# A change to a kernel

A Trainium2 kernel in raw Bass. Each change is traced through the code before it is run; then its result is given, and at the end why.

## The inputs

From the reference program:

~~~python
kernel_name = 'mk_adaln_d1_jaxref_r4_19ba95'
~~~

The reference program's inputs, by name, type and shape:

~~~text
L0_attn_u: float32 [2, 2048, 512]
L0_attn_W_in: float32 [2320, 512]
L0_attn_W_conv: float32 [1280, 1, 4]
L0_attn_b_conv: float32 [1280]
L0_attn_dt_bias: float32 [16]
L0_attn_A_log: float32 [16]
L0_attn_Dp: float32 [16]
L0_attn_norm_w: float32 [1024]
L0_attn_W_out: float32 [512, 1024]
L0_ffn_wq_gate: int32 [1408, 512]
L0_ffn_s_gate: float32 [1408]
L0_ffn_wq_up: int32 [1408, 512]
L0_ffn_s_up: float32 [1408]
L0_ffn_wq_down: int32 [512, 1408]
L0_ffn_s_down: float32 [512]
L0_c: float32 [2, 512]
L0_wmod: float32 [512, 3072]
~~~

## The kernel

This version passes the check below. Parts that the changes do not touch are left out, as marked.

~~~python
from contextlib import ExitStack
import concourse.bass as bass
from concourse import mybir
F32 = mybir.dt.float32
FR = mybir.dt.float32r
I32 = mybir.dt.int32
ALU = mybir.AluOpType
ACT = mybir.ActivationFunctionType
AX_X = mybir.AxisListType.X
P = 128
EPS = 1e-5
FLOOR = 0.25
# ... lines 13 to 20 left out
def wait(eng, sem, n, per, c):
    v = count(n, per, c)
    if v > 0:
        eng.wait_ge(sem, v)
# ... lines 25 to 33 left out
def spread_gate(nc, dve, out, cols, done):
    nc.vector.tensor_copy(out, cols.unsqueeze(2).broadcast_to([P, out.shape[1], P])).then_inc(done, 1)
class Setup:
    ROWS = 3
    def __init__(self, nc, T, A, sem):
        self.nc, self.T, self.A = nc, T, A
        KD = T.D // P
        Z, X0 = T.DI - T.ZQ, T.DI + T.H
        self.c_in, self.param_in, self.row_in, self.wout_in = (
            sem(s) for s in ("c_in", "param_in", "row_in", "wout_in"))
        self.mod_in = [[sem(f"mod_in{s}_{half}") for half in range(2)] for s in range(6)]
        self.silu_c_done, self.mod_done, self.mod_read, self.cols_done, self.cols_read = (
            sem(s) for s in ("silu_c_done", "mod_done", "mod_read", "cols_done", "cols_read"))
        self.gate_step, self.spread_done, self.rows_done, self.rows_read = (
# ... lines 48 to 54 stand in the diff
        self.stage = [(block(flat(A.siluz), KD, T.ZQ + T.H), 0, KD, Z, X0),
                      (block(flat(A.raw), KD, 5 * P), 0, KD, X0, X0 + 5 * P),
                      (block(flat(A.xc[1]), KD, 5 * P), 0, KD, X0 + 5 * P, X0 + 10 * P),
                      (block(A.S[0], 2, 4 * P), 0, 2, 0, 4 * P),
                      (block(A.S[1], 2, 4 * P), 2, 4, 0, 4 * P),
                      (block(A.yt, KD, Z - 4 * P), 0, KD, 4 * P, Z)]
        self.win_in = [sem(f"win_in{i}") for i in range(len(self.stage))]
        self.wm = [block(flat(t), KD, T.D) for t in (A.L[0], A.L[1], A.L[0], A.L[1], A.Wo, A.xc[1])]
        self.mod_bank = [A.psum[5 + s % 2][0:2, :] for s in range(6)]
        self.mod_rows = [flat(A.gT)[0:2, :], A.XD[0:2, 0:T.D]]
        self.cols = [A.psum[7][:, 2 * KD * s:2 * KD * (s + 1)].rearrange("p (k b) -> p k b", b=2) for s in range(6)]
        self.gates = {2: A.gate1c, 5: T.gate2c}
        self.wo_stage = [A.ob[:], A.xr[:], A.yt[:, 0:T.D], A.yt[:, T.D:2 * T.D]]
        self.prow, self.wrow = flat(A.Gm)[:, 0:P], A.X[:, 0:4 * P]
        self.turned = A.psum[4]
    def load_params(self, act):
        T, A = self.T, self.A
        r = 0
        for src in (T.bconv, T.normw, T.sgate_in, T.sup_in, T.sdown):
            m = src.shape[0] // P
            act.dma_start(self.prow[r:r + m, :], src.rearrange("(m p) -> m p", p=P)).then_inc(self.param_in, 16)
# ... lines 76 to 82 stand in the diff
        nc, T, A = self.nc, self.T, self.A
        KH = T.DI // P // 2
        w_mod = T.wmod.rearrange("(k p) (s n) -> s p k n", p=P, s=6)
        w_in = T.winT.rearrange("(k p) n -> p k n", p=P)
        def section(s):
            for half in range(2):
                k = slice(2 * half, 2 * half + 2)
                sp.dma_start(self.wm[s][:, k, :], w_mod[s][:, k, :]).then_inc(self.mod_in[s][half], 16)
        def win(i):
            buf, k0, k1, n0, n1 = self.stage[i]
            sp.dma_start(buf, w_in[:, k0:k1, n0:n1]).then_inc(self.win_in[i], 16)
        with nc.allow_non_contiguous_dma(reason="columns of the condition"):
            sp.dma_start(A.cT[:], T.cT.rearrange("(k p) b -> p k b", p=P)).then_inc(self.c_in, 16)
        section(0)
# ... lines 97 to 113 left out
        nc, T, A = self.nc, self.T, self.A
# ... lines 115 to 137 left out
    def low(self, dve, i):
        A = self.A
        buf, k0, k1, n0, n1 = self.stage[i]
        dve.wait_ge(self.win_high, i + 1)
        self.nc.vector.tensor_tensor(A.Wlo[:, k0:k1, n0:n1], buf, A.Whi[:, k0:k1, n0:n1].bitcast(F32),
                                     ALU.subtract).then_inc(self.win_low, 1)
    def read_mod(self, act, s):
        act.wait_ge(self.mod_done, s + 1)
        if s >= 2:
            act.wait_ge(self.cols_done, s - 1)
        self.nc.scalar.activation(self.mod_rows[s % 2], self.mod_bank[s], ACT.Copy).then_inc(self.mod_read, 1)
    def scalar(self, act, evac_ln):
        nc, A = self.nc, self.A
        act.wait_ge(self.c_in, 16)
        nc.scalar.activation(A.sc[:], A.cT[:], ACT.Silu).then_inc(self.silu_c_done, 1)
        self.load_params(nc.scalar)
        self.read_mod(act, 0)
        self.read_mod(act, 1)
        self.high(act, 0)
        act.wait_ge(self.cols_read, 2)
        evac_ln()
# ... lines 159 to 165 stand in the diff
    def wout_hi(self, act):
        A = self.A
        act.wait_ge(self.wout_in, 16 * (len(self.wo_stage) + 1))
        for k, w in enumerate(self.wo_stage):
            self.nc.scalar.activation(A.Wohi[:, k, :], w, ACT.Identity, scale=A.normw[:, k:k + 1]) \
                .then_inc(self.wout_high, 1)
    def wout_scale(self, act):
        A, KH = self.A, len(self.wo_stage)
        for k in range(self.T.DI // P - KH):
            w = A.Wo[:, k, :]
            self.nc.scalar.activation(w, w, ACT.Identity, scale=A.normw[:, KH + k:KH + k + 1]) \
                .then_inc(self.wout_scaled, 1)
    def wout_lo(self, dve):
        A = self.A
        for k, w in enumerate(self.wo_stage):
            dve.wait_ge(self.wout_high, k + 1)
            self.nc.vector.scalar_tensor_tensor(A.Wolo[:, k, :], w, A.normw[:, k:k + 1],
                                                A.Wohi[:, k, :].bitcast(F32), ALU.mult, ALU.subtract) \
                .then_inc(self.wout_low, 1)
    def read_params(self, dve):
        nc, T, A = self.nc, self.T, self.A
        m, r = T.CD // P, T.params.shape[1]
        dve.wait_ge(self.param_turned, 1)
        nc.vector.tensor_copy(T.params[:], self.turned[:, 0:r]).then_inc(self.param_read, 1)
        nc.vector.tensor_copy(A.wconv[:, :, :].rearrange("p m k -> p k m"),
                              self.turned[:, r:r + 4 * m].rearrange("p (k m) -> p k m", m=m)) \
            .then_inc(self.param_read, 1)
    def vector(self, dve, stats, norm, split_h):
        stats()
        norm()
        self.vectors(dve, 0)
        self.vectors(dve, 1)
        self.low(dve, 0)
# ... lines 199 to 209 stand in the diff
        self.nc.vector.tensor_scalar(self.T.modc[:, i], self.cols[s], float(i % 2), None, ALU.add) \
            .then_inc(self.cols_read, 1)
    def gate(self, dve, s):
        nc, g, i = self.nc, self.gates[s], (2, 5).index(s)
        t = self.A.gtmp[i]
        dve.wait_ge(self.cols_done, s + 1)
        nc.vector.tensor_scalar(t[:], self.cols[s], 0.0, 2.0, ALU.is_ge, ALU.mult).then_inc(self.gate_step, 1)
        dve.wait_ge(self.gate_step, 4 * i + 1)
        nc.vector.tensor_scalar(t[:], t[:], -1.0, None, ALU.add).then_inc(self.gate_step, 1)
        dve.wait_ge(self.gate_step, 4 * i + 2)
        nc.vector.tensor_tensor(g[:], self.cols[s], t[:], ALU.mult).then_inc(self.gate_step, 1)
        dve.wait_ge(self.gate_step, 4 * i + 3)
        nc.vector.scalar_tensor_tensor(g[:], g[:], FLOOR, t[:], ALU.max, ALU.mult).then_inc(self.gate_step, 1)
        dve.wait_ge(self.gate_step, 4 * i + 4)
# ... lines 224 to 226 left out
    def scale_gate(self, dve):
        T, A = self.T, self.A
        self.nc.vector.tensor_tensor(T.gate2c[:], T.gate2c[:], A.sdown.unsqueeze(2).broadcast_to([P, T.D // P, 2]),
                                     ALU.mult).then_inc(self.gate_step, 1)
# ... lines 231 to 250 left out
        A = self.A
# ... lines 252 to 261 left out
        T, A = self.T, self.A
# ... lines 263 to 269 left out
    def gate_rows(self, pe):
        A = self.A
        for b in range(2):
            pe.wait_ge(self.spread_done, b + 1)
            pe.wait_ge(self.mod_read, 5 + b)
            for k in range(self.T.D // P):
                mm = self.nc.tensor.matmul(A.psum[5 + b][:, k * P:(k + 1) * P], A.gsp[b][:, k, :], A.ident[:],
                                           start=True, stop=True)
            mm.then_inc(self.rows_done, 1)
def mixer_stage(nc, T, A, ff, ctx):
    D, DI, H, HD = T.D, T.DI, T.H, T.HD
    KD, KI = D // P, DI // P
    KH = KI // 2
    MX = T.CD // P
# ... lines 284 to 289 stand in the diff
    X0 = DI + H
    ZQ = T.ZQ
    Z = DI - ZQ
    sem = lambda name: ctx.enter_context(nc.semaphore(name))
    setup = Setup(nc, T, A, sem)
    resid_in, cs_out = sem("resid_in"), sem("cs_out")
    wq_in, wq_out, widened, measured, top_step = (
        sem(s) for s in ("wq_in", "wq_out", "widened", "measured", "top_step"))
    ghi_done, glo_done = sem("ghi_done"), sem("glo_done")
    x_in, cs_in, x1_out = ([sem(f"{s}{c}") for c in range(NC)] for s in ("x_in", "cs_in", "x1_out"))
    cs_done, G_done = sem("cs_done"), sem("G_done")
    a_filled, a_emptied = sem("a_filled"), sem("a_emptied")
    t_filled, t_emptied = sem("t_filled"), sem("t_emptied")
    yoff_done, ydiag_done, state_done = sem("yoff_done"), sem("ydiag_done"), sem("state_done")
    silu_done, siluq_done, e3_done, edt_done, decay_done, sq_done = (
        sem(s) for s in ("silu_done", "siluq_done", "e3_done", "edt_done", "decay_done", "sq_done"))
# ... lines 306 to 313 stand in the diff
    accs, tps = A.psum[0:2], A.psum[2:4]
    small, yoff, ydiag, state = A.psum[4:8]
    x_d, x1_d = T.x, T.x1
    hT = (A.hThi, A.hTlo)
    h32 = A.XD[:, :].rearrange("p (k t) -> p k t", k=KD)
    Win = (A.Whi, A.Wlo)
    gT, Wo = (A.gThi, A.gTlo), (A.Wohi, A.Wolo)
    PARTS = ((0, 0), (0, 1), (1, 0))
    A_ORDER = [("zdt", 0), ("zdt", 1)] + [("m", m) for m in range(9)] + [("out", 0)] + \
              [("m", m) for m in range(9, MX)] + [("z", j) for j in range(4)] + [("out", 1)]
    T_ORDER = [("x", 0, 0), ("x", 0, 1), ("x", 0, 2), ("x", 1, 0), ("x", 1, 1), ("x", 1, 2),
               ("g", 0, 0), ("g", 0, 1), ("g", 1, 0), ("g", 1, 1), ("ln", 0), ("ln", 1)]
    def a_slot(n, key):
        if n == 0:
# ... lines 328 to 367 left out
    def _(sp):
# ... lines 369 to 398 left out
        def turn(n, b):
# ... lines 400 to 408 left out
            if has_own(n):
                load_wq(n, 0)
                wait(sp, sums_step, n, 3, 3)
                for c in range(NC):
                    wait(sp, cs_in[c], u, 16, 16)
                sp.dma_start(T.cs_d.rearrange("c h l -> (c h) l"), A.csT[:]).then_inc(cs_out, 16)
                wait(sp, cs_out, n, 16, 16)
            for c in range(NC):
                if n == 0:
                    sp.wait_ge(setup.mod_done, 3 + c)
                if has_own(n):
                    wait(sp, ydiag_done, u, 2 * NC, 2 * (c + 1))
                    sp.dma_start(A.L[c][:].rearrange("p h l -> p (h l)"),
                                 T.cs_d[c].rearrange("h l -> (h l)").rearrange("(a x) -> a x", a=1)
                                 .broadcast_to([P, H * P])).then_inc(cs_in[c], 16)
# ... lines 424 to 447 left out
    def _(pool):
        def rstd(n):
            for c in range(NC):
                wait(pool, stats_step, n, 2 * NC, 2 * (c + 1))
                wait(pool, normed, before(n), NC, c + 1)
                nc.gpsimd.tensor_scalar(A.rstd[:, c:c + 1], A.mv[c][:, 1:2], 1.0, EPS, ALU.mult, ALU.add) \
# ... lines 454 to 462 left out
        def times_D(n, u, c):
# ... lines 464 to 467 left out
            nc.gpsimd.tensor_tensor(A.XD[:].rearrange("p (h d) -> p h d", h=H),
                                    A.X[:].rearrange("p (h d) -> p h d", h=H),
                                    A.Drow[:].unsqueeze(2).broadcast_to([P, H, HD]), ALU.mult).then_inc(XD_done, 1)
        def inv_rms(n, u, c):
            if u != 0:
                r, off = a_slot(u, ("out", c))
                wait(pool, a_emptied, u, A_USES, off + r + 1)
            wait(pool, sq_done, u, NC, c + 1)
            nc.gpsimd.tensor_scalar(A.rs[:, c:c + 1], A.ssq[:, c:c + 1], 1.0 / DI, EPS, ALU.mult, ALU.add) \
                .then_inc(rs_step, 1)
            wait(pool, rs_step, u, 2 * NC, 2 * c + 1)
            nc.gpsimd.tensor_tensor(A.rs[:, c:c + 1], A.rs[:, c:c + 1], T.neg_half[:], ALU.pow).then_inc(rs_step, 1)
        def residual(n, u, b, c):
            a_wait(pool, a_emptied, n, ("out", c), 1)
            nc.gpsimd.tensor_tensor(A.ob[:], A.ob[:], T.gate_row[1 - b][:], ALU.mult).then_inc(out_step, 1)
            wait(pool, out_step, u, 2 * NC, 2 * c + 1)
            wait(pool, resid_in, u, NC * 16, (c + 1) * 16)
            nc.gpsimd.tensor_tensor(A.xr[:], A.ob[:], A.xr[:], ALU.add).then_inc(out_step, 1)
        def turn(n, b):
            u = before(n)
            own, bef, nxt = has_own(n), has_before(n), has_next(n)
            if bef:
                times_D(n, u, 0)
                times_D(n, u, 1)
                inv_rms(n, u, 0)
            rstd_next(n)
            if bef:
                residual(n, u, b, 0)
                inv_rms(n, u, 1)
                residual(n, u, b, 1)
        turns(lambda: setup.gpsimd(pool, lambda: rstd(0)), lambda: turn(0, 0), turn)
        turn(N, 0)
        ff.gpsimd(pool)
    @block.scalar
    def _(act):
        def evac_ln(n, b, turn_n):
            for j in range(2):
                ps = t_wait(act, t_filled, turn_n, ("ln", j), 1)
                if j == 0 and turn_n != -1:
                    wait(act, sq_done, before(turn_n), NC, NC)
                for q in range(2):
                    k = 2 * j + q
                    last = nc.scalar.activation(h32[:, k, :], ps[:, q * SC:(q + 1) * SC], ACT.Identity,
                                                bias=T.modc[:, 2 * (n == N), k, b:b + 1],
                                                scale=T.modc[:, 2 * (n == N) + 1, k, b:b + 1])
                last.then_inc(t_emptied, 1)
        def widen(n, s):
            wait(act, wq_in, wq_chunk(n, s), 16, 16)
            nc.scalar.activation(A.wst[:], A.wst[:].bitcast(I32), ACT.Copy, bias=-ZERO_POINT) \
# ... lines 517 to 533 left out
        def evac_tile(n, b, m):
            ps = a_wait(act, a_filled, n, ("m", m), 1)
            wait(act, tail_step, n, 2, 0)
            wait(act, yoff_done, before(n), 2 * NC, 0)
            nc.scalar.activation(A.raw[:, m, 3:3 + SC], ps[:, 0:SC], ACT.Copy)
            nc.scalar.activation(A.xc[b][:, m, :], ps[:, 0:SC], ACT.Identity, bias=A.bconv[:, m:m + 1],
                                 scale=A.wconv[:, m, 3:4]).then_inc(a_emptied, 1)
# ... lines 541 to 550 left out
        def evac_zdt(n, b, c):
# ... lines 552 to 555 left out
            nc.scalar.activation(A.zdt[b][:, c, :], ps[:, 0:ZQ + H], ACT.Copy).then_inc(a_emptied, 1)
# ... lines 557 to 560 left out
        def evac_x(n, u, c):
            for f in range(2):
                ps = t_wait(act, t_filled, n, ("x", c, f), 1)
                if f == 0:
                    wait(act, ydiag_done, u, 2 * NC, 2 * c)
                    wait(act, state_done, u, 2 * NC, 2 * c)
                    wait(act, Xdec_done, u, NC, c)
# ... lines 568 to 573 left out
        def evac_g(n, u, c):
            ps = t_wait(act, t_filled, n, ("g", c, 0), 1)
            if c:
                a_wait(act, a_filled, n, ("out", 0), 1)
            elif u != 0:
                a_wait(act, a_filled, u, ("out", 1), 1)
            nc.scalar.activation(A.gThi[:, :, :].rearrange("p k t -> p (k t)"), ps[:, 0:W], ACT.Copy) \
                .then_inc(ghi_done, 1)
            ps = t_wait(act, t_filled, n, ("g", c, 1), 1)
            wait(act, glo_done, u, NC, c + 1)
            nc.scalar.activation(A.gT[:, :, :].rearrange("p k t -> p (k t)"), ps[:, 0:W], ACT.Copy) \
                .then_inc(t_emptied, 2)
        def exp_sums(u):
            wait(act, sums_step, u, 3, 3)
# ... lines 588 to 598 stand in the diff
        def square(u, c):
            wait(act, gated, u, NC, c + 1)
            wait(act, rs_step, u, 2 * NC, 2 * c + 2 - 2 * NC)
            nc.scalar.activation(A.XD[:], A.yt[:], ACT.Square, accum_out=A.ssq[:, c:c + 1]).then_inc(sq_done, 1)
        def scale_out(n, u, c):
            ps = a_wait(act, a_filled, n, ("out", c), 1)
            wait(act, rs_step, u, 2 * NC, 2 * c + 2)
            wait(act, out_step, u, 2 * NC, 2 * c)
            nc.scalar.activation(A.ob[:], ps[:], ACT.Identity, scale=A.rs[:, c:c + 1]).then_inc(a_emptied, 1)
        def first():
            n, b = 0, 0
            setup.exp_A(act)
            setup.high(act, 2)
            evac_zdt(n, b, 0)
# ... lines 613 to 636 left out
            setup.read_mod(act, 5)
            widen(n, 0)
            evac_tile(n, b, 9)
            silu_tile(n, b, 5)
            setup.wout_scale(act)
            silu_z(n, 0)
            setup.wout_hi(act)
            setup.read_gate_row(act, 0)
            silu_tile(n, b, 6)
            silu_z(n, 1)
            measure(n, 0)
            silu_tile(n, b, 7)
            evac_ln(after(n), 1 - b, n)
            silu_z(n, 2)
# ... lines 651 to 663 stand in the diff
            own, bef, nxt = has_own(n), has_before(n), has_next(n)
            if own:
                evac_zdt(n, b, 0)
            if bef:
                evac_x(n, u, 0)
            if own:
                evac_zdt(n, b, 1)
                evac_tile(n, b, 0)
            if bef:
                evac_B(n, u, 0)
            if own:
                widen_extra(n)
                evac_tile(n, b, 1)
                evac_tile(n, b, 2)
# ... lines 678 to 705 left out
                measure(n, 0)
            if bef:
                evac_g(n, u, 1)
                square(u, 1)
            if own:
                silu_tile(n, b, 4)
                silu_tile(n, b, 5)
                silu_z(n, 2)
                silu_tile(n, b, 6)
                widen_second(n)
            if nxt:
                evac_ln(after(n), 1 - b, n)
            if own:
                silu_tile(n, b, 7)
# ... lines 720 to 734 stand in the diff
            evac_x(n, u, 0)
            ff.silu_gate(act, 0, 1)
            ff.silu_gate(act, 0, 2)
            evac_B(n, u, 0)
            ff.silu_gate(act, 0, 3)
            ff.silu_gate(act, 0, 4)
            evac_x(n, u, 1)
            evac_g(n, u, 0)
            ff.silu_gate(act, 0, 5)
            square(u, 0)
            ff.silu_gate(act, 0, 6)
            ff.silu_gate(act, 0, 7)
            scale_out(n, u, 0)
            evac_g(n, u, 1)
# ... lines 749 to 757 left out
    def _(dve):
# ... lines 759 to 766 left out
        def norm(n, turn_n, c):
            wait(dve, rstd_step, n, 2 * NC, 2 * c + 2)
            nc.vector.tensor_scalar(A.xl[c][:], A.xl[c][:], A.mv[c][:, 0:1], A.rstd[:, c:c + 1],
                                    ALU.subtract, ALU.mult).then_inc(normed, 1)
        def split_h(n, turn_n, c):
# ... lines 772 to 779 left out
            nc.vector.tensor_tensor(A.hTlo[:, :, s], h, A.hThi[:, :, s].bitcast(F32),
                                    ALU.subtract).then_inc(split, 1)
        def conv(n, b, m, j):
# ... lines 783 to 787 left out
            nc.vector.scalar_tensor_tensor(A.xc[b][:, m, :], A.raw[:, m, j:j + SC], A.wconv[:, m, j:j + 1],
                                           A.xc[b][:, m, :], ALU.mult, ALU.add).then_inc(done, 1)
        def tails(n, b):
# ... lines 791 to 794 left out
            wait(dve, tail_step, n, 2, 0)
            nc.vector.tensor_copy(A.tail[b][:], A.raw[:, :, SC:SC + 3]).then_inc(tail_step, 1)
            nc.vector.tensor_copy(A.raw[:, :, 0:3], A.tail[1 - b][:]).then_inc(tail_step, 1)
        sp0, sp1, sp2, sp3, sp4, sp5 = A.sp
        def dt_first(n, b):
            a_wait(dve, a_emptied, n, ("zdt", 1), 1)
            wait(dve, softplus_step, n, SP_STEPS, 0)
            nc.vector.tensor_tensor(sp0[:], A.zdt[b][:, :, ZQ:ZQ + H],
                                    A.dtb[:].unsqueeze(1).broadcast_to([P, NC, H]), ALU.add) \
                .then_inc(softplus_step, 1)
            wait(dve, softplus_step, n, SP_STEPS, 1)
            nc.vector.scalar_tensor_tensor(sp1[:], sp0[:], -1.0, sp0[:], ALU.mult, ALU.min) \
                .then_inc(softplus_step, 1)
        def softplus(n, s):
            if s == 0:
                wait(dve, edt_done, n, 1, 1)
                ins = nc.vector.tensor_scalar(sp2[:], sp1[:], 2.0, None, ALU.add)
            else:
                wait(dve, softplus_step, n, SP_STEPS, s + 2)
            if s == 1:
                ins = nc.vector.reciprocal(sp2[:], sp2[:])
            elif s == 2:
                ins = nc.vector.tensor_tensor(sp3[:], sp1[:], sp2[:], ALU.mult)
            elif s == 3:
                ins = nc.vector.tensor_tensor(sp4[:], sp3[:], sp3[:], ALU.mult)
            elif s == 4:
                ins = nc.vector.tensor_scalar(sp5[:], sp4[:], 1.0 / 15.0, None, ALU.mult)
            elif 5 <= s <= 10:
                ins = nc.vector.scalar_tensor_tensor(sp5[:], sp5[:], 1.0 / (23 - 2 * s), sp4[:], ALU.add, ALU.mult)
            elif s == 11:
                ins = nc.vector.scalar_tensor_tensor(sp5[:], sp5[:], 1.0, sp3[:], ALU.add, ALU.mult)
            elif s == 12:
                ins = nc.vector.tensor_scalar(sp0[:], sp0[:], 0.0, None, ALU.max)
# ... lines 828 to 854 stand in the diff
            nc.vector.tensor_tensor(A.Gm[:], small[:, 0:NC * P].rearrange("p (c l) -> p c l", c=NC),
                                    A.triu[:].unsqueeze(1).broadcast_to([P, NC, P]), ALU.mult).then_inc(G_masked, 1)
        def scores(u, c, f):
            if c == 0 and f == 0:
# ... lines 859 to 866 stand in the diff
        def heads(x, f):
            return x[:, f * W:(f + 1) * W].rearrange("p (h d) -> p h d", h=HH)
        def decay_X(n, u, c):
            t_wait(dve, t_emptied, n, ("x", c, 1), 1)
            wait(dve, e3_done, u, 1, 1)
            wait(dve, ydiag_done, u, 2 * NC, 2 * c + 2)
            wait(dve, XD_done, u, NC, c + 1)
            o = 2 * NC * H + c * H
            nc.vector.tensor_tensor(A.X[:].rearrange("p (h d) -> p h d", h=H),
                                    A.X[:].rearrange("p (h d) -> p h d", h=H),
                                    A.e3[:, o:o + H].unsqueeze(2).broadcast_to([P, H, HD]),
                                    ALU.mult).then_inc(Xdec_done, 1)
        def read_yoff(n, u, b, c, f):
            wait(dve, yoff_done, u, 2 * NC, 2 * c + f + 1)
            if f == 0:
# ... lines 882 to 886 left out
                wait(dve, e3_done, u, 1, 1)
                if u == 0 and c == 0:
                    dve.wait_ge(setup.const_step, 11)
            nc.vector.tensor_tensor(heads(A.yt, f), yoff[:, 0:W].rearrange("p (h d) -> p h d", h=HH), e3(0, c, f),
                                    ALU.mult).then_inc(yoff_read, 1)
        def decay_S(u, b, c, f):
            if u != N - 1 or c == 0:
                wait(dve, yoff_done, u, 2 * NC, 2 * c + f + 1)
                wait(dve, e3_done, u, 1, 1)
                nc.vector.tensor_tensor(heads(A.S[1 - b], f), heads(A.S[1 - b], f), e3(1, c, f),
                                        ALU.mult).then_inc(S_step, 1)
# ... lines 898 to 902 left out
        def gate(n, u, b, c):
# ... lines 904 to 908 left out
            nc.vector.tensor_tensor(A.yt[:, 0:Z], A.yt[:, 0:Z], A.siluz[:, c, :], ALU.mult).then_inc(gate_z, 1)
            wait(dve, siluq_done, u, 1, 1)
            nc.vector.tensor_tensor(A.yt[:, Z:], A.yt[:, Z:], A.zdt[1 - b][:, c, 0:ZQ], ALU.mult).then_inc(gated, 1)
# ... lines 912 to 917 left out
        def low_g(n, u, c):
            wait(dve, ghi_done, u, NC, c + 1)
            ps = t_wait(dve, t_filled, n, ("g", c, 0), 1)
            nc.vector.tensor_tensor(A.gTlo[:, :, :].rearrange("p k t -> p (k t)"), ps[:, 0:W],
                                    A.gThi[:, :, :].rearrange("p k t -> p (k t)").bitcast(F32),
                                    ALU.subtract).then_inc(glo_done, 1)
        def top_square(n):
            if n == N - 1:
                wait(dve, measured, NWQ, 1, 0)
                nc.vector.tensor_reduce(T.wtop[:], A.wsq[:], AX_X, ALU.max).then_inc(top_step, 1)
        def exact_flag(n):
            if n == N - 1:
                ff.vector_flag(dve)
                ff.vector_spread(dve)
        def prologue():
            setup.vector(dve, lambda: [stats(0, c) for c in range(NC)], lambda: [norm(0, -1, c) for c in range(NC)],
                         lambda: [split_h(0, -1, c) for c in range(NC)])
        def first():
            n, b = 0, 0
# ... lines 937 to 943 stand in the diff
            conv(n, b, 0, 1)
            conv(n, b, 0, 2)
            softplus(n, 0)
            conv(n, b, 2, 0)
            conv(n, b, 1, 0)
            conv(n, b, 2, 1)
            conv(n, b, 1, 1)
            softplus(n, 1)
            conv(n, b, 1, 2)
            conv(n, b, 2, 2)
            softplus(n, 2)
            setup.gate(dve, 2)
            softplus(n, 3)
            setup.low(dve, 4)
# ... lines 958 to 984 left out
            stats(after(n), 0)
            setup.spread(dve)
            stats(after(n), 1)
            conv(n, b, 8, 0)
            conv(n, b, 7, 1)
            conv(n, b, 7, 2)
            setup.vectors(dve, 4)
            conv(n, b, 9, 0)
            conv(n, b, 8, 1)
            norm(after(n), n, 0)
            conv(n, b, 9, 1)
            norm(after(n), n, 1)
            setup.gate(dve, 5)
            conv(n, b, 9, 2)
# ... lines 999 to 1008 stand in the diff
        def turn(n, b):
            u = before(n)
            own, bef, nxt = has_own(n), has_before(n), has_next(n)
            if bef:
                mask_G(u)
                scores(u, 0, 0)
                scores(u, 0, 1)
                read_yoff(n, u, b, 0, 0)
                decay_S(u, b, 0, 0)
                scores(u, 1, 0)
            if own:
                conv(n, b, 0, 0)
            if bef:
# ... lines 1022 to 1103 left out
                conv(n, b, 6, 2)
                conv(n, b, 7, 2)
            if bef:
                read_ydiag(n, u, 1, 1)
                gate(n, u, b, 1)
            if own:
                conv(n, b, 8, 0)
            if nxt:
                norm(after(n), n, 0)
                norm(after(n), n, 1)
            if own:
                top_square(n)
                conv(n, b, 9, 0)
                conv(n, b, 8, 1)
# ... lines 1118 to 1132 stand in the diff
            if own:
                tails(n, b)
            if nxt:
# ... lines 1136 to 1142 stand in the diff
            n, u, b = N, N - 1, 0
            mask_G(u)
            scores(u, 0, 0)
            scores(u, 0, 1)
            ff.read_rows(dve)
            read_yoff(n, u, b, 0, 0)
            decay_S(u, b, 0, 0)
            ff.hidden(dve, 0, 0)
            decay_S(u, b, 0, 1)
            read_ydiag(n, u, 0, 0)
            read_yoff(n, u, b, 0, 1)
            ff.hidden(dve, 0, 1)
            read_ydiag(n, u, 0, 1)
            decay_X(n, u, 0)
# ... lines 1157 to 1188 left out
    def _(pe):
# ... lines 1190 to 1200 left out
        def product(out, pairs, parts):
            last = len(pairs) * len(parts) - 1
            i = 0
            for wp, ap in parts:
                for lhs, rhs in pairs:
                    mm = nc.tensor.matmul(out, lhs(wp, ap), rhs(wp, ap), start=(i == 0), stop=(i == last))
                    i += 1
            return mm
        def project_zdt(n, c):
# ... lines 1210 to 1212 left out
            mm = product(ps[:, 0:ZQ + H],
                         [(lambda w, a, k=k: hT[a][:, k, s], lambda w, a, k=k: Win[w][:, k, Z:Z + ZQ + H])
# ... lines 1215 to 1232 left out
        def scores_G(n, u, b):
            wait(pe, silu_done, u, MX, MX)
            wait(pe, sums_step, n, 3, 0)
# ... lines 1236 to 1239 left out
            mm.then_inc(G_done, 1)
        def cumulate(n):
            wait(pe, softplus_step, n, SP_STEPS, SP_STEPS)
            wait(pe, G_masked, n, 1, 0)
            a = A.a[:, :, :].rearrange("p c h -> p (c h)")
            column_halves(nc, small[:, 0:NC * H], A.triu[:], a)
            column_halves(nc, small[:, NC * H:2 * NC * H], A.ones[:], a)
            mm = nc.tensor.matmul(small[0:NC * H, 2 * P:3 * P], a, A.triu[:], start=True, stop=True)
            mm.then_inc(cs_done, 1)
        def turn_flag(n):
            if n == N - 1:
                pe.wait_ge(top_step, 1)
                wait(pe, sums_step, n, 3, 3)
# ... lines 1253 to 1280 left out
        def y_diag(n, u, c, f):
            wait(pe, M_done, u, 2 * NC, 2 * c + f + 1)
# ... lines 1283 to 1288 left out
            for h in range(HH):
                g = f * HH + h
                mm = column_halves(nc, ps[:, h * HD:(h + 1) * HD], A.L[c][:, g, :],
                                   A.X[:, g * HD:(g + 1) * HD])
            mm.then_inc(ydiag_done, 1)
        def states(n, u, c, f):
            wait(pe, Xdec_done, u, NC, c + 1)
# ... lines 1296 to 1316 left out
        def project_out(n, u, c):
            wait(pe, ghi_done, u, NC, c + 1)
            if n == 1:
                pe.wait_ge(setup.wout_scaled, KI - KH)
# ... lines 1321 to 1441 left out
        def drain(project):
# ... lines 1443 to 1449 left out
            wait(pe, G_masked, u, 1, 1)
# ... lines 1451 to 1481 left out
class FeedForward:
# ... lines 1483 to 1486 left out
    def __init__(self, nc, T, B, sem):
        self.nc, self.T, self.B = nc, T, B
        self.KD, self.KH = T.D // P, T.HID // P
        self.N = len(self.TURNS)
        self.NC = [size // P for _, _, size in self.TURNS]
        self.first = [sum(self.NC[:t]) for t in range(self.N + 1)]
        self.uses = [[sum(n > c for n in self.NC[:t]) for c in range(4)] for t in range(self.N + 1)]
        self.resid_in = sem("ff_resid_in")
        self.x_in, self.out_sent = ([sem(f"{s}{c}") for c in range(4)] for s in ("ff_x_in", "ff_out_sent"))
        self.t_filled, self.t_emptied = sem("ff_t_filled"), sem("ff_t_emptied")
        self.gate_done, self.up_done, self.down_done, self.gate_read, self.hid_step = (
            sem(s) for s in ("gate_done", "up_done", "down_done", "gate_read", "hid_step"))
        self.stats_step, self.rstd_step, self.normed, self.split, self.down_read, self.summed = (
            sem(s) for s in ("ff_stats_step", "ff_rstd_step", "ff_normed", "ff_split", "down_read", "summed"))
        self.flag_step, self.flag_turned = sem("flag_step"), sem("flag_turned")
        self.rows_spread, self.rows_done, self.rows_read = sem("ff_rows_spread"), sem("ff_rows_done"), sem("ff_rows_read")
        self.hid_w_in = [sem(f"hid_w_in{g}") for g in range(len(self.HID_GROUPS))]
        self.down_w_in = [sem(f"down_w_in{g}") for g in range(len(self.DOWN_GROUPS))]
# ... lines 1505 to 1519 left out
    def load_weights(self, sp):
        T, B = self.T, self.B
# ... lines 1522 to 1525 left out
        for g, (m0, m1) in enumerate(self.HID_GROUPS):
            s = slice(m0 * P, m1 * P)
            for w, src in ((B.Wg, wg_d), (B.Wu, wu_d)):
                sp.dma_start(w[:, :, s].bitcast(F32), src[:, :, s]).then_inc(self.hid_w_in[g], 16)
# ... lines 1530 to 1536 left out
        B, T = self.B, self.T
# ... lines 1538 to 1550 left out
    def rstd(self, pool, t):
        nc, B = self.nc, self.B
        for c in range(self.NC[t]):
# ... lines 1554 to 1557 left out
            nc.gpsimd.tensor_scalar(B.rstd[:, c:c + 1], B.mv[c][:, 1:2], 1.0, EPS, ALU.mult, ALU.add) \
# ... lines 1559 to 1571 left out
    def silu_gate(self, act, t, m):
# ... lines 1573 to 1575 left out
        self.nc.scalar.activation(B.sg[m % 2][:, 0:size], self.gates[m % 2][:, 0:size], ACT.Silu,
                                  scale=self.T.sgate[:, m:m + 1]).then_inc(self.gate_read, 1)
    def evac_ln(self, act, t, tiles):
        T, B, KD = self.T, self.B, self.KD
        b, _, size = self.TURNS[t]
        for k in tiles:
# ... lines 1582 to 1584 left out
            self.nc.scalar.activation(B.h32[:, k, 0:size], self.tps[k % 2][:, 0:size], ACT.Identity,
                                      bias=T.modc[:, 2, k, b:b + 1], scale=T.modc[:, 3, k, b:b + 1]) \
# ... lines 1587 to 1608 left out
    def norm(self, dve, t, c):
        B = self.B
        wait(dve, self.rstd_step, self.norm_base(t) + c, 2, 2)
        self.nc.vector.tensor_scalar(B.xl[c][:], B.xl[c][:], B.mv[c][:, 0:1], B.rstd[:, c:c + 1],
                                     ALU.subtract, ALU.mult).then_inc(self.normed, 1)
    def split_h(self, dve, t):
        nc, B, KD, size = self.nc, self.B, self.KD, self.TURNS[t][2]
        for k in range(KD):
# ... lines 1617 to 1623 left out
            nc.vector.tensor_tensor(lo, h32, hi.bitcast(F32), ALU.subtract).then_inc(self.split, 1)
    def hidden(self, dve, t, m):
# ... lines 1626 to 1634 left out
        nc.vector.scalar_tensor_tensor(hid, self.ups[m % 2][:, 0:size], self.T.sup[:, m:m + 1], B.sg[m % 2][:, 0:size],
                                       ALU.mult, ALU.mult).then_inc(self.hid_step, 1)
# ... lines 1637 to 1639 left out
        nc.vector.tensor_tensor(lo, hid, hi.bitcast(F32), ALU.subtract).then_inc(self.hid_step, 1)
# ... lines 1641 to 1654 left out
    def read_down(self, dve, t, c):
# ... lines 1656 to 1658 left out
        self.nc.vector.tensor_tensor(B.ob[c % 2][:], self.downs[c % 2][:], B.gate_row[self.TURNS[t][0]][:], ALU.mult) \
# ... lines 1660 to 1752 left out
def adaln_block(nc, T):
    T.D, T.DI, T.CD, T.H, T.HD, T.S, T.HID = 512, 1024, 1280, 16, 64, 2048, 1408
    T.NIN = T.DI + T.CD + T.H
    T.SC, T.SC2 = 256, 512
    T.ZQ = 256
    KD, KI, MX, KH = T.D // P, T.DI // P, T.CD // P, T.HID // P
    NC = T.SC // P
    T.x1 = nc.dram_tensor("x1_scratch", [2, T.S, T.D], F32, kind="Internal").ap()
    T.wf = nc.dram_tensor("widened_scratch", list(T.wq.shape), F32, kind="Internal").ap()
    T.cs_d = nc.dram_tensor("sums_scratch", [NC, T.H, P], F32, kind="Internal").ap()
    with ExitStack() as outer:
        def sb(ctx, name, shape, dt=F32):
            return ctx.enter_context(nc.sbuf_tensor(name, shape, dt))
        psum = [outer.enter_context(nc.psum_tensor(f"bank{i}", [P, 512], F32)) for i in range(8)]
        T.modc = sb(outer, "modc", [P, 4, KD, 2])
        T.neg_half = sb(outer, "neg_half", [P, 1])
        T.gate2c, T.wtop = sb(outer, "gate2_cols", [P, KD, 2]), sb(outer, "wtop", [P, 1])
        T.params = sb(outer, "params", [P, MX + KI + 2 * KH + KD])
        T.sgate, T.sup = T.params[:, MX + KI:MX + KI + KH], T.params[:, MX + KI + KH:MX + KI + 2 * KH]
# ... lines 1772 to 1775 left out
        T.gate_row = [sb(outer, f"gate_row{b}", [P, T.D]) for b in range(2)]
        with ExitStack() as ctx:
            A = Tensors()
            A.psum, A.ident = psum, ident
            A.Whi, A.Wlo = sb(ctx, "W_in_high", [P, KD, T.NIN], FR), sb(ctx, "W_in_low", [P, KD, T.NIN], FR)
            A.raw = sb(ctx, "conv_in", [P, MX, 3 + T.SC])
            xc0, S0 = sb(ctx, "xBC0", [P, MX, T.SC]), sb(ctx, "state0", [P, T.DI])
            zdt0 = sb(ctx, "z_dt0", [P, NC, T.ZQ + T.H])
            A.xl = [sb(ctx, f"x_tile{c}", [P, T.D]) for c in range(NC)]
            A.wst = sb(ctx, "wq_rows", [P, 512])
            A.triu, A.ones = sb(ctx, "triu", [P, P]), sb(ctx, "ones", [P, P])
            A.Wohi, A.Wolo = (sb(ctx, s, [P, KI // 2, T.D], FR) for s in ("W_out_high", "W_out_low"))
            A.Wo = sb(ctx, "W_out", [P, KI - KI // 2, T.D])
            A.cT, A.sc = sb(ctx, "cT", [P, KD, 2]), sb(ctx, "silu_c", [P, KD, 2])
            A.wconv, A.bconv = sb(ctx, "wconv", [P, MX, 4]), T.params[:, 0:MX]
            A.normw, A.sdown = T.params[:, MX:MX + KI], T.params[:, MX + KI + 2 * KH:MX + KI + 2 * KH + KD]
# ... lines 1792 to 1798 stand in the diff
            A.mv = [sb(ctx, f"mean_var{c}", [P, 2]) for c in range(NC)]
            A.rstd, A.rs, A.ssq = (sb(ctx, s, [P, NC]) for s in ("rstd", "inv_rms", "square_sum"))
            A.tail = [sb(ctx, f"conv_tail{b}", [P, MX, 3]) for b in range(2)]
            A.xc = [xc0, sb(ctx, "xBC1", [P, MX, T.SC])]
            A.siluz = sb(ctx, "silu_z", [P, NC, T.DI - T.ZQ])
            A.zdt = [zdt0, sb(ctx, "z_dt1", [P, NC, T.ZQ + T.H])]
            A.sp = [sb(ctx, f"softplus{j}", [P, NC, T.H]) for j in range(6)]
            A.a = sb(ctx, "dtA", [P, NC, T.H])
            A.s3, A.e3 = sb(ctx, "sums", [P, 3 * NC * T.H]), sb(ctx, "exp_sums", [P, 3 * NC * T.H])
            A.csT = sb(ctx, "sumsT", [NC * T.H, P])
            A.L = [sb(ctx, f"decay{c}", [P, T.H, P]) for c in range(NC)]
            A.Gm = sb(ctx, "G_masked", [P, NC, P])
            A.X, A.XD = sb(ctx, "X", [P, T.DI]), sb(ctx, "X_D", [P, T.DI])
            A.Btok = sb(ctx, "B_rows", [P, P])
# ... lines 1813 to 1842 left out
def kernel(**inputs):
# ... lines 1844 to 1852 left out
    T = Tensors()
    T.x = put("x", inputs["L0_attn_u"])
# ... lines 1855 to 1857 left out
    T.winT = put("W_inT", np.concatenate([w_in[:, :di], w_in[:, -h:], w_in[:, di:-h]], axis=1))
    T.woutT = put("W_outT", np.asarray(inputs["L0_attn_W_out"]).T)
    T.wconv = put("W_conv", inputs["L0_attn_W_conv"])
    T.bconv = put("b_conv", inputs["L0_attn_b_conv"])
    T.dtb = put("dt_bias_in", inputs["L0_attn_dt_bias"])
    T.alog = put("A_log", inputs["L0_attn_A_log"])
    T.Dp = put("Dp", inputs["L0_attn_Dp"])
    T.normw = put("norm_w", inputs["L0_attn_norm_w"])
    wq = [np.ascontiguousarray(np.asarray(inputs[f"L0_ffn_wq_{w}"]).T).reshape(-1, 512) for w in ("gate", "up", "down")]
    T.wq = put("wqT", np.concatenate(wq, axis=0))
    T.sgate_in = put("s_gate", inputs["L0_ffn_s_gate"])
    T.sup_in = put("s_up", inputs["L0_ffn_s_up"])
    T.sdown = put("s_down", inputs["L0_ffn_s_down"])
    T.cT = put("cT_in", np.asarray(inputs["L0_c"]).T)
    T.wmod = put("w_mod", inputs["L0_wmod"])
    T.out = nc.dram_tensor("out", inputs["L0_attn_u"].shape, F32, kind="ExternalOutput").ap()
# ... lines 1874 to 1876 left out
~~~

## The check

Each version is built for the chip and then run in the instruction-level simulator with its race detector on. The run must end, and the outputs must be finite and agree with the reference within bounds. A version can fail by a data race, a semaphore race, a deadlock, NaN or inf, wrong values, a read of memory that it has not written, or a refusal by the build. The simulator fills memory that was never written with NaN and refuses most reads of bytes that still belong to an earlier tile.

## Change 1, to the kernel above

~~~diff
--- before.py
+++ after.py
@@ -48,7 +48,7 @@
             sem(s) for s in ("gate_step", "spread_done", "rows_done", "rows_read"))
         self.param_turned, self.param_read = sem("param_turned"), sem("param_read")
         self.win_high, self.win_low, self.const_step = sem("win_high"), sem("win_low"), sem("const_step")
-        self.a_done, self.a_ready, self.wout_scaled = sem("a_done"), sem("a_ready"), sem("wout_scaled")
+        self.a_done, self.wout_scaled = sem("a_done"), sem("wout_scaled")
         self.wout_high, self.wout_low = sem("wout_high"), sem("wout_low")
         flat = lambda t: t[:, :, :].rearrange("p a b -> p (a b)")
         block = lambda t, k, n: t[:, 0:k * n].rearrange("p (k n) -> p k n", n=n)
@@ -76,7 +76,7 @@
             r += m
         act.dma_start(self.wrow[0:T.CD // P, :], T.wconv.rearrange("(m p) o k -> m (p o k)", p=P)) \
             .then_inc(self.param_in, 16)
-        for row, src in ((A.dtb, T.dtb), (A.negA, T.alog), (A.Drow, T.Dp)):
+        for row, src in ((A.dtb, T.dtb), (A.expA, T.alog), (A.Drow, T.Dp)):
             act.dma_start(row[:], src.rearrange("(a h) -> a h", a=1).broadcast_to([P, src.shape[0]])) \
                 .then_inc(self.row_in, 16)
     def sync(self, sp, load_x):
@@ -159,7 +159,7 @@
         self.high(act, 1)
     def exp_A(self, act):
         act.wait_ge(self.row_in, 16 * self.ROWS)
-        self.nc.scalar.activation(self.A.negA[:], self.A.negA[:], ACT.Exp).then_inc(self.a_done, 1)
+        self.nc.scalar.activation(self.A.expA[:], self.A.expA[:], ACT.Exp).then_inc(self.a_done, 1)
     def read_gate_row(self, act, b):
         act.wait_ge(self.rows_done, b + 1)
         self.nc.scalar.activation(self.T.gate_row[b][:], self.A.psum[5 + b][:], ACT.Copy).then_inc(self.rows_read, 1)
@@ -199,11 +199,6 @@
         split_h()
         self.low(dve, 1)
         self.read_params(dve)
-    def minus_A(self, dve):
-        nc, A = self.nc, self.A
-        dve.wait_ge(self.a_done, 1)
-        nc.vector.tensor_scalar(A.negA[:], A.negA[:], -1.0, None, ALU.mult).then_inc(self.a_ready, 1)
-        dve.wait_ge(self.a_ready, 1)
     def vectors(self, dve, s):
         i = (0, 1, 3, 4).index(s)
         dve.wait_ge(self.cols_done, s + 1)
@@ -284,6 +279,7 @@
     SC, NC = T.SC, T.SC // P
     N = 2 * T.S // SC
     HH = H // 2
+    HQ = HH // 2
     W = HH * HD
     SP_STEPS = 17
     T_USES, A_USES = 12, 18
@@ -306,8 +302,8 @@
     stats_step, normed, split, softplus_step, sums_step = (
         sem(s) for s in ("stats_step", "normed", "split", "softplus_step", "sums_step"))
     conv_even, conv_odd = sem("conv_even"), sem("conv_odd")
-    tail_step, diff_done, G_masked, M_done, Xdec_done = (
-        sem(s) for s in ("tail_step", "diff_done", "G_masked", "M_done", "Xdec_done"))
+    tail_step, G_masked, M_done, Xdec_done = (
+        sem(s) for s in ("tail_step", "G_masked", "M_done", "Xdec_done"))
     yoff_read, ydiag_read, S_step = sem("yoff_read"), sem("ydiag_read"), sem("S_step")
     rstd_step, XD_done, y_summed, gate_z, gated, rs_step, out_step = (
         sem(s) for s in ("rstd_step", "XD_done", "y_summed", "gate_z", "gated", "rs_step", "out_step"))
@@ -588,11 +584,16 @@
             wait(act, S_step, u, 4 * NC, 0)
             wait(act, Xdec_done, u, NC, 0)
             wait(act, yoff_read, u, 2 * NC, 0)
-            nc.scalar.activation(A.e3[:], A.s3[:], ACT.Exp).then_inc(e3_done, 1)
-        def exp_decay(u, c, f):
-            wait(act, diff_done, u, 2 * NC, 2 * c + f + 1)
-            x = A.L[c][:, f * HH:(f + 1) * HH, :]
-            nc.scalar.activation(x, x, ACT.Exp).then_inc(decay_done, 1)
+            nc.scalar.activation(A.e3[:], A.s3[:], ACT.Exp, scale=-1.0).then_inc(e3_done, 1)
+        def exp_decay(u, c, f, q):
+            if q == 0:
+                wait(act, cs_in[c], u, 16, 16)
+                wait(act, sums_step, u, 3, 3)
+            for h in range(f * HH + q * HQ, f * HH + (q + 1) * HQ):
+                x = A.L[c][:, h, :]
+                last = nc.scalar.activation(x, x, ACT.Exp, bias=A.s3[:, c * H + h:c * H + h + 1], scale=-1.0)
+            if q == HH // HQ - 1:
+                last.then_inc(decay_done, 1)
         def exp_dt(n):
             wait(act, softplus_step, n, SP_STEPS, 2)
             nc.scalar.activation(A.sp[1][:], A.sp[1][:], ACT.Exp).then_inc(edt_done, 1)
@@ -651,13 +652,17 @@
             silu_tile(n, b, 8)
             silu_z(n, 3)
             silu_tile(n, b, 9)
-            exp_decay(n, 0, 0)
+            exp_decay(n, 0, 0, 0)
+            exp_decay(n, 0, 0, 1)
             widen_second(n)
-            exp_decay(n, 0, 1)
+            exp_decay(n, 0, 1, 0)
+            exp_decay(n, 0, 1, 1)
             setup.read_gate_row(act, 1)
             exp_sums(n)
-            exp_decay(n, 1, 0)
-            exp_decay(n, 1, 1)
+            exp_decay(n, 1, 0, 0)
+            exp_decay(n, 1, 0, 1)
+            exp_decay(n, 1, 1, 0)
+            exp_decay(n, 1, 1, 1)
             measure_second(n)
         def turn(n, b):
             u = before(n)
@@ -720,15 +725,19 @@
                 silu_tile(n, b, 8)
                 silu_z(n, 3)
                 silu_tile(n, b, 9)
-                exp_decay(n, 0, 0)
+                exp_decay(n, 0, 0, 0)
+                exp_decay(n, 0, 0, 1)
             if bef:
                 scale_out(n, u, 1)
             if own:
-                exp_decay(n, 0, 1)
+                exp_decay(n, 0, 1, 0)
+                exp_decay(n, 0, 1, 1)
                 measure_second(n)
-                exp_decay(n, 1, 0)
+                exp_decay(n, 1, 0, 0)
+                exp_decay(n, 1, 0, 1)
                 exp_sums(n)
-                exp_decay(n, 1, 1)
+                exp_decay(n, 1, 1, 0)
+                exp_decay(n, 1, 1, 1)
         def drain():
             n, u = N, N - 1
             ff.silu_gate(act, 0, 0)
@@ -828,27 +837,21 @@
             elif s == 13:
                 ins = nc.vector.scalar_tensor_tensor(sp5[:], sp5[:], 2.0, sp0[:], ALU.mult, ALU.add)
             elif s == 14:
-                ins = nc.vector.tensor_tensor(A.a[:], sp5[:], A.negA[:].unsqueeze(1).broadcast_to([P, NC, H]),
+                if n == 0:
+                    dve.wait_ge(setup.a_done, 1)
+                ins = nc.vector.tensor_tensor(A.a[:], sp5[:], A.expA[:].unsqueeze(1).broadcast_to([P, NC, H]),
                                               ALU.mult)
             ins.then_inc(softplus_step, 1)
         def sums(n):
             wait(dve, cs_done, n, 1, 1)
             wait(dve, e3_done, n, 1, 0)
             wait(dve, cs_out, n, 16, 0)
-            wait(dve, diff_done, n, 2 * NC, 0)
+            wait(dve, decay_done, n, 2 * NC, 0)
             nc.vector.tensor_copy(A.s3[:, 0:2 * NC * H], small[:, 0:2 * NC * H]).then_inc(sums_step, 1)
             wait(dve, sums_step, n, 3, 1)
             nc.vector.tensor_tensor(A.s3[:, 2 * NC * H:3 * NC * H], A.s3[:, NC * H:2 * NC * H],
                                     A.s3[:, 0:NC * H], ALU.subtract).then_inc(sums_step, 1)
             nc.vector.tensor_copy(A.csT[:], small[0:NC * H, 2 * P:3 * P]).then_inc(sums_step, 1)
-        def diff(u, c, f):
-            if f == 0:
-                wait(dve, cs_in[c], u, 16, 16)
-                wait(dve, sums_step, u, 3, 3)
-            for h in range(f * HH, (f + 1) * HH):
-                last = nc.vector.tensor_scalar(A.L[c][:, h, :], A.L[c][:, h, :], A.s3[:, c * H + h:c * H + h + 1],
-                                               0.0, ALU.subtract, ALU.min)
-            last.then_inc(diff_done, 1)
         def mask_G(u):
             wait(dve, G_done, u, 1, 1)
             wait(dve, M_done, u, 2 * NC, 0)
@@ -859,8 +862,8 @@
                 wait(dve, G_masked, u, 1, 1)
             wait(dve, decay_done, u, 2 * NC, 2 * c + f + 1)
             x = A.L[c][:, f * HH:(f + 1) * HH, :]
-            nc.vector.tensor_tensor(x, x, A.Gm[:, c, :].unsqueeze(1).broadcast_to([P, HH, P]), ALU.mult) \
-                .then_inc(M_done, 1)
+            nc.vector.scalar_tensor_tensor(x, x, 1.0, A.Gm[:, c, :].unsqueeze(1).broadcast_to([P, HH, P]),
+                                           ALU.min, ALU.mult).then_inc(M_done, 1)
         def e3(kind, c, f):
             o = kind * NC * H + c * H + f * HH
             return A.e3[:, o:o + HH].unsqueeze(2).broadcast_to([P, HH, HD])
@@ -937,7 +940,6 @@
             setup.low(dve, 2)
             dve.wait_ge(setup.row_in, 16 * setup.ROWS)
             dt_first(n, b)
-            setup.minus_A(dve)
             setup.low(dve, 3)
             dve.wait_ge(setup.const_step, 9)
             conv(n, b, 0, 0)
@@ -999,10 +1001,6 @@
             conv(n, b, 8, 2)
             tails(n, b)
             setup.scale_gate(dve)
-            diff(n, 0, 0)
-            diff(n, 0, 1)
-            diff(n, 1, 0)
-            diff(n, 1, 1)
             split_h(after(n), n, 0)
             setup.wout_lo(dve)
             split_h(after(n), n, 1)
@@ -1118,15 +1116,12 @@
             if bef:
                 low_g(n, u, 1)
             if own:
-                diff(n, 0, 0)
                 conv(n, b, 8, 2)
-                diff(n, 0, 1)
                 conv(n, b, 9, 1)
             if bef:
                 decay_S(u, b, 1, 1)
                 read_state(u, b, 1, 0)
             if own:
-                diff(n, 1, 0)
                 conv(n, b, 9, 2)
             if nxt:
                 split_h(after(n), n, 0)
@@ -1136,7 +1131,6 @@
                 split_h(after(n), n, 1)
             if own:
                 exact_flag(n)
-                diff(n, 1, 1)
             if bef:
                 read_state(u, b, 1, 1)
         def drain():
@@ -1792,7 +1786,7 @@
             A.gate1c = sb(ctx, "gate1_cols", [P, KD, 2])
             A.gtmp = [sb(ctx, f"gate_sign{i}", [P, KD, 2]) for i in range(2)]
             A.wsq = sb(ctx, "wq_squares", [P, T.wq.shape[0] // P])
-            A.dtb, A.negA, A.Drow = sb(ctx, "dt_bias", [P, T.H]), sb(ctx, "negA", [P, T.H]), sb(ctx, "Drow", [P, T.H])
+            A.dtb, A.expA, A.Drow = sb(ctx, "dt_bias", [P, T.H]), sb(ctx, "expA", [P, T.H]), sb(ctx, "Drow", [P, T.H])
             A.xr = sb(ctx, "x_resid", [P, T.D])
             A.ob = sb(ctx, "branch", [P, T.D])
             A.bst = [sb(ctx, f"bn_stats{c}", [P, 6]) for c in range(NC)]
~~~

### Trace

1. The hunks in order.
- Setup drops the semaphore `a_ready`.
- `load_params` puts `T.alog` into `A.expA`, the renamed `negA`.
- `exp_A` works in place on `A.expA` and increments `a_done`.
- `minus_A` disappears.
- `HQ = HH // 2` is new; `diff_done` is gone.
- `exp_sums` takes `scale=-1.0`.
- `exp_decay` becomes one ACTIVATE per head, with bias from `A.s3`, in quarters q.
- The ACT streams of `first` and `turn` call the quarters.
- `softplus` step 14 waits on `a_done` at n == 0 and multiplies by `expA`.
- `sums` waits on `decay_done` instead of `diff_done`.
- `diff` and its calls go.
- `scores` becomes a `scalar_tensor_tensor` with min 1.0, then mult by `Gm`.
- The calls of `minus_A` and `diff` go, and the allocation is renamed with its shape kept.

2. Are signs consistent? `A.a` was softplus times a negative A; it is now positive. The cumulative sums in `small` are therefore P = -cs. `A.s3` holds P, the total Ptot, and in its third part Ptot - P, by `A.s3[:, NC * H:2 * NC * H], A.s3[:, 0:NC * H], ALU.subtract`. Exp with scale -1 gives exp(cs), exp(total) and exp(total - cs), the same three quantities as before.

3. Decay matrix. The old form was exp(min(cs_l - cs_s, 0)). `A.L[c][:, h, :]` is the DMA broadcast of P_l, and `A.s3[:, c * H + h]` is P_s on the partition. The Trainium skill's ScalarE page gives func(scale * in + bias), so the result is exp(P_s - P_l) = exp(cs_l - cs_s). Since exp is monotone, min with 1 after exp equals min with 0 before it. The tensor-tensor form computes (x min 1.0) * Gm in the operand order that the other calls use, such as `1.0 / (23 - 2 * s), sp4[:], ALU.add, ALU.mult`.

4. Does the removed early clamp create NaN? For l < s the exponent is positive, up to the sum of dt·A over 127 rows, and above about 88 exp overflows to inf. The next operation is `ALU.min` with 1.0, giving 1, before the multiply by a `Gm` element that `A.triu` made 0. So inf times 0 is never formed. The argument itself is finite, so no NaN arises. An intermediate inf in `A.L` remains possible; whether the drawn inputs reach it is not printed, nor is whether the simulator objects to an inf that is not in an output. This stays an open risk.

5. Head loop by hand, HH = 8, HQ = 4. Call (c=0, f=0, q=0) covers heads 0..3, q=1 covers 4..7 and increments, as HH // HQ - 1 = 1. Call (1,1,0) covers 8..11 with bias columns 24..27; (1,1,1) covers 12..15, columns 28..31. All lie in the first 2·16 columns. `decay_done` rises 4 per turn = 2·NC, matching `2 * c + f + 1` in `scores`. The increment sits on the eighth head only; ScalarE's queue is strict FIFO by the skill's PSUM page, and every head is a separate disjoint row of L.

6. What orders the data for ACT? At q == 0 it waits `cs_in[c]` for 16·(u+1), the whole DMA count, and `sums_step` for 3·(u+1), so L and s3 are written. q == 1 follows on the same queue. Could `cs_in[c]` receive another increment meanwhile? The next load waits `ydiag_done`, which needs `M_done`, which needs `decay_done`, which follows ACT's wait. No second increment can meet it. That same chain covers overwriting L under ACT or DVE. At n = 0 the loads wait `setup.mod_done` 3 + c, for the staged sections 2 and 3.

7. Is s3 safe to overwrite? For n = 1, `sums` waits `decay_done` 4 and `e3_done` 1. All bias readers and the `exp_sums` reader are finished. At n = 0 both counts are 0 and nothing has read s3. At n = 15, the last turn, `decay_done` must be 60, the total of fifteen turns. DVE's own earlier writes of s3 and csT are also covered, because ACT's increments come after `sums_step` 3·n. So the wait for 3n + 1 afterwards is met by one increment only.

8. `expA`. Rows come by DMA, and `exp_A` waits `row_in` 48 before the in-place Exp. Step 14 at n = 0 waits `a_done` 1; later turns are behind it on DVE. `SP_STEPS` 17 = 2 + 15 is unchanged, since the minus step counted on `a_ready`. Does a conv depend on the removed wait? `setup.low(dve, 2)` waits `win_high` 3, incremented by `high(act, 2)`, which ACT issues after `exp_A`; the fact was already held before that point.

9. Waits lost with `diff`: `cs_in[c]`, `sums_step` 3 and `diff_done`. Candidates that may have leaned on them are `split_h`, `read_state` and `tails`. At n = 0 the `cs_in` chain passes the sums and `mod_done`, which say nothing about PE's z projections reading hT, so `split_h` needs its own wait in either version. Lines 772 to 779 are left out. `wout_lo` shows its own wait on `wout_high`. `tails` came before diff in `first`. `scores` reads L through `decay_done`, behind ACT's wait on the DMA. `mask_G` waits `G_done` and `M_done` itself.

10. Deadlock? In `turn`, ACT's quarters stand where the halves stood. Their old wait on `diff_done` already required `cs_in` and `sums_step`, so the new dependencies are a subset. `sums(n)` waits on ACT work from turn n-1, whose needs are SP loads behind `ydiag_done` for n-2. `exp_sums` between (1,0) and (1,1) waits the previous turn's reads, as before. DVE blocks less than before, and no cycle appears.

11. Legality. The bias is a [P,1] fp32 SBUF operand and scale is an immediate. In `scores` both tensor inputs start at partition 0, so the quadrant hang named in the skill's VectorE page does not apply. No PSUM is involved. The broadcast `Gm` operand keeps its old shape, and allocation sizes do not change.

12. Weighing. Algebra, counters and hazards close. The riskiest new access is ACT's bias read of `A.s3`, closed by `wait(dve, decay_done, n, 2 * NC, 0)`. The remaining danger is an inf inside L before the clamp, which `ALU.min` removes before any product. A pass is forecast, with that inf as the main reservation.

Verdict before the run: it passes the check (chance of passing: 76 in 100).

### Result

The version produced NaN or inf.

~~~text
NonfiniteError: dt.float32@decay0_set+128:[[2048, 128], [1, 128]]_acted has 1 nonfinite elements, 0.006103515625%
~~~

## Trying a fix

Step 4 left this fault open: `exp_decay` overflows before `ALU.min` in `scores`. `decay0_set+128` is head 1 of `A.L[0]`; one of 128 by 128 elements is 0.0061 percent. A repair must clamp the exponent before Exp; ScalarE can, keeping `diff` off the Vector engine.

~~~diff
--- before.py
+++ after.py
@@ -303,6 +303,6 @@
         sem(s) for s in ("stats_step", "normed", "split", "softplus_step", "sums_step"))
     conv_even, conv_odd = sem("conv_even"), sem("conv_odd")
-    tail_step, G_masked, M_done, Xdec_done = (
-        sem(s) for s in ("tail_step", "G_masked", "M_done", "Xdec_done"))
+    tail_step, G_masked, M_done, Xdec_done, decay_clamped = (
+        sem(s) for s in ("tail_step", "G_masked", "M_done", "Xdec_done", "decay_clamped"))
     yoff_read, ydiag_read, S_step = sem("yoff_read"), sem("ydiag_read"), sem("S_step")
     rstd_step, XD_done, y_summed, gate_z, gated, rs_step, out_step = (
@@ -585,5 +585,5 @@
             wait(act, Xdec_done, u, NC, 0)
             wait(act, yoff_read, u, 2 * NC, 0)
-            nc.scalar.activation(A.e3[:], A.s3[:], ACT.Exp, scale=-1.0).then_inc(e3_done, 1)
+            nc.scalar.activation(A.e3[:], A.s3[:], ACT.Exp).then_inc(e3_done, 1)
         def exp_decay(u, c, f, q):
             if q == 0:
@@ -592,5 +592,10 @@
             for h in range(f * HH + q * HQ, f * HH + (q + 1) * HQ):
                 x = A.L[c][:, h, :]
-                last = nc.scalar.activation(x, x, ACT.Exp, bias=A.s3[:, c * H + h:c * H + h + 1], scale=-1.0)
+                last = nc.scalar.activation(x, x, ACT.Relu, bias=A.s3[:, c * H + h:c * H + h + 1])
+            last.then_inc(decay_clamped, 1)
+            parts = HH // HQ
+            wait(act, decay_clamped, u, 2 * NC * parts, (2 * c + f) * parts + q + 1)
+            x = A.L[c][:, f * HH + q * HQ:f * HH + (q + 1) * HQ, :]
+            last = nc.scalar.activation(x, x, ACT.Exp, scale=-1.0)
             if q == HH // HQ - 1:
                 last.then_inc(decay_done, 1)
@@ -848,5 +853,6 @@
             wait(dve, cs_out, n, 16, 0)
             wait(dve, decay_done, n, 2 * NC, 0)
-            nc.vector.tensor_copy(A.s3[:, 0:2 * NC * H], small[:, 0:2 * NC * H]).then_inc(sums_step, 1)
+            nc.vector.tensor_scalar(A.s3[:, 0:2 * NC * H], small[:, 0:2 * NC * H], -1.0, None, ALU.mult) \
+                .then_inc(sums_step, 1)
             wait(dve, sums_step, n, 3, 1)
             nc.vector.tensor_tensor(A.s3[:, 2 * NC * H:3 * NC * H], A.s3[:, NC * H:2 * NC * H],
~~~

`A.s3` now holds the negated sums, so Relu gives max(P_l - P_s, 0) and Exp with scale -1 sees no positive argument. `exp_sums` drops its scale to match. The new semaphore rises 8 per turn in call order, each rise waited for on ScalarE before the in-place Exp. Risks are an unprinted reader of `A.s3`, though its sign is the one before the change, and a second fault hidden by the NaN stop. A pass is likely. Chance of passing: 86 in 100.

The patched version passed the check.

The run confirms that a bound before Exp cures the fault; it was not run on a chip. No run tested the negated `A.s3` separately from the Relu. The patch gives up the one-pass form: each quarter is now four Relus, a wait on `decay_clamped` and one Exp, and `exp_sums` loses its new scale. The `ALU.min` with 1.0 in `scores` stays, with no positive exponent left to clamp.

## Why change 1 failed

The deciding rule is that a nonfinite value produced by a ScalarE activation fails the run at that activation, even in SBUF and even where a later clamp and mask would remove it. The check lists "NaN or inf" as a failure without saying where, and the message names an intermediate tensor. Before the change the `0.0, ALU.subtract, ALU.min` of `diff` protected these lines: Exp never saw a positive argument.

By the code a chip would probably be unharmed: min with 1.0 turns inf or a huge value into 1, and the masked `Gm` element is 0. This was not run there.

The trace in hindsight. Step 4 found the place and left it as an open risk. It said that whether the simulator objects to an inf that is not in an output is not printed. That was fair: the check asks for finite outputs and lists "NaN or inf" without a place, and only the message settles it. The unqualified listing was still a reason to weigh the risk more heavily. The size of the exponent was open too, since the values of `A_log` and `dt_bias` are not printed.

The deleted clamp was a sign that the exponent needed a bound, and the discarded triangle reaches across 127 steps of dt·A. Step 12 then relied on `ALU.min` before the product to remove the danger, though it kept the inf as its main reservation. That prevents inf times 0, but it runs after the instruction whose result is inspected.

Step 3's equality of the two clamps holds for the clamped result, but it says nothing of the value between Exp and the clamp. The patched version restores a bound at that point. The recounted figures stand: bias columns 24 to 27 for call (1,1,0), 17 softplus steps, and `decay_done` 60 before turn 15. The patched version passed, so the check found no second fault in what the patch keeps of the change.

To carry over. When a change moves a clamp from before an Exp to after it, bound the Exp argument over every element computed, including those a later mask discards, because this check rejects an inf in an intermediate result.
